# A change to a kernel

A Trainium2 kernel in raw Bass. Each change is traced through the code before it is run; then its result is given, and at the end why.

## The inputs

The reference program's inputs, by name, type and shape:

~~~text
x: float32 [32, 128, 128]
ctx_768: float32 [32, 120, 96]
g_xattn: float32 [2]
g_ffn: float32 [2]
L0_xattn_Wq: float32 [128, 128]
L0_xattn_bq: float32 [128]
L0_xattn_Wk: float32 [96, 128]
L0_xattn_bk: float32 [128]
L0_xattn_Wv: float32 [96, 128]
L0_xattn_bv: float32 [128]
L0_xattn_Wo: float32 [128, 128]
L0_xattn_bo: float32 [128]
L0_ffn_gate_w: float32 [64, 128]
L0_ffn_gate_bias: float32 [64]
L0_ffn_eg_w: float32 [64, 64, 128]
L0_ffn_eu_w: float32 [64, 64, 128]
L0_ffn_ed_w: float32 [64, 128, 64]
L0_ffn_sg_w: float32 [128, 128]
L0_ffn_su_w: float32 [128, 128]
L0_ffn_sd_w: float32 [128, 128]
L1_xattn_Wq: float32 [128, 1024]
L1_xattn_Wk: float32 [96, 1024]
L1_xattn_Wv: float32 [96, 1024]
L1_xattn_Wo: float32 [1024, 128]
L1_xattn_bo: float32 [128]
L1_ffn_g1: float32 [128]
L1_ffn_g2: float32 [128]
L1_ffn_w_down: float32 [128, 64]
L1_ffn_wq: float32 [64, 64]
L1_ffn_wk: float32 [64, 64]
L1_ffn_wv: float32 [64, 64]
L1_ffn_w_up: float32 [64, 128]
L1_ffn_router_w: float32 [128, 8]
L1_ffn_w1: float32 [8, 128, 256]
L1_ffn_w2: float32 [8, 256, 128]
L1_ffn_w3: float32 [8, 128, 256]
~~~

## The kernel

This version passes the check below. Parts that the changes do not touch are left out, as marked.

~~~python
from contextlib import ExitStack, contextmanager
import numpy as np
import concourse.bass as bass
from concourse import mybir
F32 = mybir.dt.float32
F32R = mybir.dt.float32r
F16 = mybir.dt.float16
BF16 = mybir.dt.bfloat16
I32 = mybir.dt.int32
ALU = mybir.AluOpType
ACT = mybir.ActivationFunctionType
AX = mybir.AxisListType
P = 128
NB = 32
NQ = NB // 4
D = 128
DC = 96
NKV = 120
H = 16
HG = 4
# ... lines 21 to 24 left out
C_DH = 64
# ... lines 26 to 30 left out
def wait(eng, sem, count):
    if isinstance(count, int) and count <= 0:
        return
    eng.wait_ge(sem, count)
@contextmanager
def stepped(eng, start, end, step):
    with eng.Fori(start // step, end // step) as k:
        yield k * step
def absent(base, k, items):
    return isinstance(base, int) and not 0 <= base + k < items
def keep_high(eng, high, x):
    return eng.tensor_copy(high.bitcast(F32R), x)
def keep_low(eng, low, x, high):
    return eng.tensor_tensor(low.bitcast(F32R), x, high, ALU.subtract)
def split_product(pe, out, w, x, start=True, stop=True):
    pe.matmul(out, w[0].bitcast(F32R), x[0].bitcast(F32R), start=start, stop=False)
    pe.matmul(out, w[1].bitcast(F32R), x[0].bitcast(F32R), start=False, stop=False)
    return pe.matmul(out, w[0].bitcast(F32R), x[1].bitcast(F32R), start=False, stop=stop)
def build(nc, x, ctxT, gx, gf, w, consts, out, stop_after=99):
    top = ExitStack()
    with top:
        def sb(name, shape, dt=F32, ctx=top):
            return ctx.enter_context(nc.sbuf_tensor(name, shape, dt))
        in_use = []
        def sem(name):
            in_use.append(nc.alloc_semaphore(name))
            return in_use[-1]
# ... lines 58 to 61 left out
        bank = [top.enter_context(nc.psum_tensor(f"bank{i}", [P, 512], F32)) for i in range(8)]
        X = sb("X", [P, NB, D])
        XC = sb("XC", [P, NB, D])
        stat = sb("stat", [P, 4, NB])
        ident = sb("ident", [P, P])
# ... lines 67 to 73 left out
        small = {}
# ... lines 75 to 77 left out
        for name, shape in (("a_wq", [D, D]), ("a_wk", [DC, D]), ("a_wv", [DC, D]),
                            ("a_bq", [D, 1]), ("a_bk", [D, 1]), ("a_bvc", [D, 1]), ("a_wo", [D, D]), ("a_gate", [D, E0]),
                            ("sgT", [D, D]), ("suT", [D, D]), ("sdT", [D, D]),
                            ("c_wv", [DC, H * C_DH]), ("g1", [D, 1]), ("g2", [D, 1]),
                            ("d_down", [D, LAT]), ("d_q", [LAT, LAT]), ("d_k", [LAT, LAT]),
                            ("d_v", [LAT, LAT]), ("d_router", [D, E1])):
# ... lines 84 to 87 left out
        mT = sb("mT", [DC, H, D])
# ... lines 89 to 132 left out
            def _(pool):
                pool.memset(d_up8[:], 0.0).then_inc(s_zrow, 1)
                pool.memset(ones[:], 1.0)
                pool.wait_ge(s_load, all_loads)
                pool.tensor_copy(ident16[:], ident[:])
                pool.tensor_copy(identh[:], ident[:])
                pool.tensor_copy(causal16[:], causal[:].unsqueeze(1).broadcast_to([P, HG, P]))
            @block.scalar
            def _(act):
                act.wait_ge(s_load, all_loads)
                act.activation(tg[:], gates[:], ACT.Tanh).then_inc(s_tg, 1)
                for g in range(NG):
                    act.wait_ge(s_mt, g + 1)
                    act.activation(mT[:, HG * g:HG * g + HG, :], bank[g][0:DC, :].rearrange("p (h d) -> p h d", h=HG),
                                   ACT.Copy, scale=C_DH ** -0.5)
            @block.tensor
            def _(pe):
                pe.wait_ge(s_load, all_loads)
                for g in range(NG):
                    for j in range(HG):
                        h = HG * g + j
                        last = pe.matmul(bank[g][0:DC, j * D:(j + 1) * D], wkT[:, h, :], wqT[:, h, :],
                                         start=True, stop=True)
                    last.then_inc(s_mt, 1)
            @block.vector
            def _(dve):
                dve.wait_ge(s_tg, 1)
                dve.tensor_scalar(small["a_wo"][:], small["a_wo"][:], tg[:, 0:1], None, ALU.mult)
                dve.tensor_scalar(a_wo8[:], a_wo8[:], tg[0:64, 0:1], None, ALU.mult)
                dve.tensor_scalar(c_wo[:], c_wo[:], tg[:, 1:2], None, ALU.mult)
                dve.tensor_scalar(bo0[:], bo0[:], tg[:, 0:1], None, ALU.mult)
                dve.tensor_scalar(bo1[:], bo1[:], tg[:, 1:2], None, ALU.mult)
                dve.tensor_scalar(small["a_bq"][:], small["a_bq"][:], A_SCALE, None, ALU.mult)
        prep.close()
        def stats(tag, bias=None, second=False, src=X):
            s_v = sem(tag + "_dve")
            s_sq = sem(tag + "_squared")
            s_rs = sem(tag + "_rstd")
            s_exp = sem(tag + "_exponent_set")
# ... lines 172 to 203 left out
                def _(act):
                    if not rms_only:
                        act.wait_ge(s_v, 3)
                    act.activation(sq[:], XC[:], ACT.Square).then_inc(s_sq, 1)
                    if second:
                        act.wait_ge(s_v, 6)
                        act.activation(sq[:], XC[:], ACT.Square).then_inc(s_sq, 1)
# ... lines 211 to 221 left out
        class Norm:
# ... lines 223 to 230 left out
            def scale(self, dve, q, u):
                wait(dve, self.s_turned, q - 1)
                dve.tensor_tensor(self.xn[u][:], XC[:, bass.ds(q * 4, 4), :],
                                  stat[:, 3, bass.ds(q * 4, 4)].unsqueeze(2).broadcast_to([P, 4, D]),
                                  ALU.mult).then_inc(self.s_scaled, 1)
# ... lines 236 to 249 left out
        def over_quads(eng, body):
            body(0, 0)
            body(1, 1)
            with stepped(eng, 2, NQ, 2) as q:
                body(q, 0)
                body(q + 1, 1)
        def attend(tag, ctx, QT, KT, V, nk, wo, raw, dst):
            clamp = raw is not None
            qs = [[sb(f"{tag}_qs_{part}{i}", [P, P], ctx=ctx) for part in ("high", "low")] for i in range(2)]
            ks = [[sb(f"{tag}_ks_{part}{i}", [P, nk], ctx=ctx) for part in ("high", "low")] for i in range(2)]
            kd = [[sb(f"{tag}_kd_{part}{i}", [P, HG, nk], ctx=ctx) for part in ("high", "low")] for i in range(2)]
            vh = [sb(f"{tag}_vh{i}", [nk, H, P], ctx=ctx) for i in range(2)]
            prob = [sb(f"{tag}_prob{i}", [P, HG, nk], ctx=ctx) for i in range(8)]
            probT = [sb(f"{tag}_probT{i}", [nk, HG * P], ctx=ctx) for i in range(2)]
            negmax = sb(tag + "_negmax", [P, 4, HG], ctx=ctx)
            shift = sb(tag + "_shift", [P, 4, HG], ctx=ctx)
            floor = sb(tag + "_floor", [P, 4, HG], ctx=ctx)
            low = sb(tag + "_low", [P, 1], ctx=ctx)
            recip = [sb(f"{tag}_recip{i}", [64, 2 * P], ctx=ctx) for i in range(2)]
            headT = [sb(f"{tag}_headT{i}", [64, 2 * P], ctx=ctx) for i in range(2)]
            score_b, turn_b, out_b = bank[0:4], bank[4:6], bank[6:8]
# ... lines 271 to 275 left out
            s_score = sem(tag + "_scores")
            s_max = sem(tag + "_rowmax")
            s_shift = sem(tag + "_shift_ready")
            s_exp = sem(tag + "_exp")
            s_floor = sem(tag + "_floor_done")
            s_turn = sem(tag + "_probs_turned")
            s_copied = sem(tag + "_probs_copied")
            s_pv = sem(tag + "_pv")
            s_recip = sem(tag + "_recip_ready")
            s_head = sem(tag + "_heads_ready")
            s_y = sem(tag + "_projected")
# ... lines 287 to 289 left out
            def at(bb, k):
                return bb + k // NG, k % NG, (k // NG) % 2
# ... lines 292 to 296 left out
            with nc.Block() as block:
                @block.gpsimd
                def _(pool):
# ... lines 300 to 323 left out
                    def slot(bb, j):
                        b, g, u = at(bb, j)
                        if g == 1 and not absent(bb, j // 4 + 1, NB):
                            spread(b + 1, 1 - u)
                        if g == 2:
                            spread_values(b, u)
                    pipeline_b(pool, slot, 0)
                @block.tensor
                def _(pe):
                    pe.wait_ge(s_clear, 2)
                    def slot(bb, j):
# ... lines 335 to 388 left out
                def _(act):
                    act.wait_ge(s_low, 1)
                    def slot(bb, j):
                        if not absent(bb, (j - 5) // 4, NB) and (clamp or (j - 5) % 2 == 1):
                            copy_probs(act, bb, j - 5)
                        if not absent(bb, j // 4, NB):
# ... lines 395 to 401 left out
                            for h in range(HG):
                                acc = raw[:, bass.ds(n * 4 + h, 1)] if clamp else None
                                i = act.activation(prob[j % 8][:, h, :], score_b[g][:, h * nk:(h + 1) * nk], ACT.Exp,
                                                   bias=shift[:, g, h:h + 1], accum_out=acc)
# ... lines 406 to 408 left out
                def _(dve):
# ... lines 410 to 414 left out
                    def slot(bb, j):
# ... lines 416 to 455 left out
        def pipeline_b(eng, slot, tail):
            for bb in (0, 2):
                for j in range(8):
                    slot(bb, j)
            with stepped(eng, 4, NB - 2, 2) as bb:
                for j in range(8):
                    slot(bb, j)
            for j in range(8 + tail):
                slot(NB - 2, j)
# ... lines 465 to 468 left out
                def _(sp):
                    sp.dma_start(out.rearrange("b t d -> t b d"), X[:]).then_inc(s_dump, 16)
                    sp.wait_ge(s_dump, 16)
        stats("a_stat", bias=bo0)
        att = ExitStack()
# ... lines 474 to 479 left out
        own = ExitStack()
        norm = Norm("a", own, bank[0:2])
        cs = [sb(f"a_cs{i}", [DC, 4, NKV], ctx=own) for i in range(2)]
        s_cs = [sem(f"a_ctx_loaded{i}") for i in range(2)]
        s_kq = sem("a_qk_products")
        s_v = sem("a_v_product")
        s_qcopy = sem("a_q_copied")
        s_kcopy = sem("a_k_copied")
        s_vcopy = sem("a_v_copied")
        s_mean = sem("a_context_summed")
        with nc.Block() as block:
            @block.sync
            def _(sp):
                def body(q, u):
                    wait(sp, s_v, q - 1)
                    wait(sp, s_mean, q - 1)
                    sp.dma_start(cs[u][:], ctxT[bass.ds(q * 4, 4)].rearrange("b e t -> e b t")).then_inc(s_cs[u], 16)
                over_quads(sp, body)
# ... lines 498 to 515 left out
            def _(act):
                def body(q, u):
                    norm.copy(act, q, u)
                    act.wait_ge(norm.s_used, q + 1)
                    act.activation(QT[:, bass.ds(q * 512, 512)], bank[2][:], ACT.Identity, scale=A_SCALE,
                                   bias=small["a_bq"][:, 0:1]).then_inc(s_qcopy, 1)
                over_quads(act, body)
# ... lines 523 to 536 left out
        own = ExitStack()
        attend("a_att", own, QT, KT, V, NKV, a_wo8, raw, Y)
        own.close()
        own = ExitStack()
# ... lines 541 to 550 left out
        with nc.Block() as block:
# ... lines 552 to 566 left out
            def _(act):
                act.wait_ge(s_vm, 1)
                act.activation(vmeanT[:], bank[1][:, 0:NB], ACT.Identity, scale=1.0 / NKV,
                               bias=small["a_bvc"][:, 0:1]).then_inc(s_vmc, 1)
# ... lines 571 to 587 left out
        def experts(tag, XT, combT, nrows, wg, wu, wd, sel, units, start_from_zero, YT):
# ... lines 589 to 591 left out
            wgs = [[sb(f"{tag}_wg_{part}{i}", [P, 512], ctx=own) for part in ("high", "low")] for i in range(2)]
            wus = [[sb(f"{tag}_wu_{part}{i}", [P, 512], ctx=own) for part in ("high", "low")] for i in range(2)]
            wds = [[sb(f"{tag}_wd_{part}{i}", [P, 512], ctx=own) for part in ("high", "low")] for i in range(2)]
# ... lines 595 to 608 left out
            s_wh = sem(tag + "_weights_high")
            s_wl = sem(tag + "_weights_split")
# ... lines 611 to 614 left out
            s_y = sem(tag + "_summed")
# ... lines 616 to 631 left out
            with nc.Block() as block:
                @block.sync
                def _(sp):
                    def group(gr, wb):
# ... lines 636 to 638 left out
                        for dst, src in ((whole[0], wg), (whole[1], wu)):
                            sp.dma_start(dst[:], src[:, bass.ds(gr * 512, 512)]).then_inc(s_w[wb], 16)
# ... lines 641 to 643 left out
                        sp.dma_start(sels[wb][:], sel[:, bass.ds(gr * 512, 512)]).then_inc(s_w[wb], 16)
# ... lines 645 to 649 left out
                def high_weights(dve, gr, wb, k):
# ... lines 651 to 653 left out
                    keep_high(dve, (wgs, wus, wds)[k][wb][0][:], whole[k][:]).then_inc(s_wh, 1)
                def low_weights(pool, gr, wb, k):
                    t = (wgs, wus, wds)[k][wb]
                    pool.wait_ge(s_wh, gr * 3 + k + 1)
                    keep_low(pool, t[1][:], whole[k][:], t[0][:]).then_inc(s_wl, 1)
                @block.gpsimd
                def _(pool):
# ... lines 661 to 664 left out
                    def pair(gr, c, wb, before, prepare=False):
                        for j in range(8):
# ... lines 667 to 669 left out
                            keep_low(pool, hid_low[j % 4][:], hid[j % 2][:], hid_high[j % 4][:]).then_inc(s_h, 1)
# ... lines 671 to 674 left out
                def _(pe):
                    def down(gr, c, k, wb):
# ... lines 677 to 679 left out
                        if u == 0:
                            i = gr * 8 + c + k // 4
                            wait(pe, s_y, i - 1)
# ... lines 683 to 685 left out
                    def pair(gr, c, wb, before, prepare=False):
                        for j in range(8):
# ... lines 688 to 690 left out
                            if j == 0 and isinstance(c, int) and c == 0:
                                pe.wait_ge(s_w[wb], (gr - wb) * 32 + 64)
                                pe.wait_ge(s_wl, gr * 3 + 3)
# ... lines 694 to 711 left out
                def _(act):
                    def pair(gr, c, wb, before, prepare=False):
                        for j in range(8):
                            n = unit(gr, c, j)
                            act.wait_ge(s_g, n + 1)
                            wait(act, s_gu, n - 1)
                            act.activation(act_s[j % 2][:], gate_b[j % 2][:], ACT.Silu).then_inc(s_silu, 1)
                    walk(act, pair)
                @block.vector
                def _(dve):
                    def add(gr, c, k):
# ... lines 723 to 728 left out
                        dve.tensor_tensor(y, down_b[(k // 4) % 2][:], y, ALU.add).then_inc(s_y, 1)
                    def pair(gr, c, wb, before, prepare=False):
                        for j in range(8):
# ... lines 732 to 735 left out
                            dve.tensor_tensor(gu[j % 2][:], up_b[j % 2][:], act_s[j % 2][:], ALU.mult).then_inc(s_gu, 1)
# ... lines 737 to 739 left out
                            dve.tensor_tensor(hid[j % 2][:], comb_b[j % 2][:], gu[j % 2][:], ALU.mult).then_inc(s_p, 1)
                            dve.wait_ge(s_p, n + 1)
                            wait(dve, s_d, n - 3)
                            keep_high(dve, hid_high[j % 4][:], hid[j % 2][:]).then_inc(s_hh, 1)
# ... lines 744 to 754 left out
        def add_experts(tag, YT, gate, store):
# ... lines 756 to 761 left out
            with nc.Block() as block:
                @block.scalar
                def _(act):
                    def body(q, u):
                        wait(act, s_t, q - 1)
                        act.activation(ys[u][:], YT[:, bass.ds(q * 512, 512)], ACT.Copy,
                                       scale=gate).then_inc(s_ys, 1)
                    over_quads(act, body)
                @block.tensor
                def _(pe):
                    def body(q, u):
                        pe.wait_ge(s_ys, q + 1)
                        wait(pe, s_x, q - 1)
                        for j in range(4):
                            t = pe.transpose(bank[u][:, j * P:(j + 1) * P], ys[u][:, j * P:(j + 1) * P], ident[:])
                        t.then_inc(s_t, 1)
                    over_quads(pe, body)
                @block.vector
                def _(dve):
                    def body(q, u):
                        dve.wait_ge(s_t, q + 1)
                        d = X[:, bass.ds(q * 4, 4), :].rearrange("p b d -> p (b d)")
                        dve.tensor_tensor(d, bank[u][:], d, ALU.add).then_inc(s_x, 1)
                    over_quads(dve, body)
                if store:
                    @block.sync
                    def _(sp):
                        def body(q, u):
                            sp.wait_ge(s_x, q + 1)
                            sp.dma_start(out[bass.ds(q * 4, 4)].rearrange("b t d -> t b d"),
                                         X[:, bass.ds(q * 4, 4), :]).then_inc(s_st, 16)
                        over_quads(sp, body)
                        sp.wait_ge(s_st, 16 * NQ)
            own.close()
        BIG = 1e30
        def pad_top(pool, t, first, total, last_sem):
# ... lines 798 to 800 left out
        def route(tag, ctx, XT, combT, norm, gateT, ne, logits_to_scores, keep_store):
            s_logit = sem(tag + "_logits")
            s_xhigh = sem(tag + "_xt_high")
# ... lines 804 to 815 left out
            with nc.Block() as block:
                dve_scores, act_scores, pool_setup = logits_to_scores(router_b, s_logit, finish_comb)
                @block.gpsimd
                def _(pool):
# ... lines 820 to 823 left out
                    def body(q, u):
                        pool.wait_ge(s_xhigh, q + 1)
                        chunk = bass.ds(q * 512, 512)
                        keep_low(pool, XT[1][:, chunk], norm.xs[u][:], XT[0][:, chunk]).then_inc(s_xt, 1)
                    over_quads(pool, body)
                @block.tensor
                def _(pe):
                    def router(q, u):
                        norm.turn(pe, q, u)
                        pe.wait_ge(norm.s_xs, q + 1)
# ... lines 834 to 854 left out
                def _(act):
                    def body(q, u):
                        act.wait_ge(norm.s_turned, q + 1)
                        wait(act, s_xt, q - 1)
                        wait(act, s_logit, q - 1)
                        kw = {} if norm.gain is None else {"scale": norm.gain[:, 0:1]}
                        act.activation(norm.xs[u][:], norm.banks[u][:], ACT.Copy, **kw).then_inc(norm.s_xs, 1)
                        act_scores(act, q, u)
                    over_quads(act, body)
                @block.vector
                def _(dve):
                    def early(q, u):
                        norm.scale(dve, q, u)
                        dve.wait_ge(norm.s_xs, q + 1)
                        keep_high(dve, XT[0][:, bass.ds(q * 512, 512)], norm.xs[u][:]).then_inc(s_xhigh, 1)
                        dve_scores(dve, q, u)
                    def late(q, u):
                        dve.wait_ge(s_ct, q + 1)
                        dve.tensor_copy(combT[:, bass.ds(q * 512, 512)], cbank[u]).then_inc(s_cc, 1)
# ... lines 874 to 896 left out
        XT = [sb(f"b_XT_{part}", [P, NB * P], ctx=moe) for part in ("high", "low")]
        YT = sb("b_YT", [P, NB * P], ctx=moe)
        combT = sb("b_combT", [P, NB * P], F16, ctx=moe)
        own = ExitStack()
        norm = Norm("b", own, bank[0:2])
# ... lines 902 to 916 left out
        def b_scores(router_b, s_logit, finish_comb):
            def dve_scores(dve, q, u):
# ... lines 919 to 941 left out
                chain(dve.tensor_tensor(cw[:], cw[:], ms[:, :, 0:E0], ALU.mult))
                chain(dve.tensor_reduce(ssum[:], cw[:], AX.X, ALU.add))
                chain(dve.tensor_scalar(ssum[:], ssum[:], 1e-8, 1.0 / COMB_UP, ALU.add, ALU.mult))
                dve.reciprocal(ssum[:], ssum[:]).then_inc(s_rc, 1)
                dve.wait_ge(s_rc, q + 1)
                dve.tensor_tensor(cw[:], cw[:], ssum[:].unsqueeze(2).broadcast_to([P, 4, E0]), ALU.mult).then_inc(s_cwd, 1)
# ... lines 948 to 960 left out
        route("b_route", own, XT, combT, norm, small["a_gate"], E0, b_scores, None)
        own.close()
        own = ExitStack()
# ... lines 964 to 967 left out
        sh_w = [[sb(f"sh_w{i}_{part}", [P, P], ctx=own) for part in ("high", "low")] for i in range(3)]
# ... lines 969 to 977 left out
        with nc.Block() as block:
            @block.gpsimd
            def _(pool):
                for k, name in enumerate(("sgT", "suT", "sdT")):
                    pool.wait_ge(s_swh, k + 1)
                    keep_low(pool, sh_w[k][1][:], small[name][:], sh_w[k][0][:]).then_inc(s_swl, 1)
                def body(q, u):
                    pool.wait_ge(s_shhh, q + 1)
                    wait(pool, s_sd, q - 1)
                    keep_low(pool, s_hid_low[u][:], s_hid[u][:], s_hid_high[u][:]).then_inc(s_shh, 1)
                over_quads(pool, body)
            @block.tensor
            def _(pe):
                def first(q, u):
                    wait(pe, s_shp, q - 1)
                    x_parts = [t[:, bass.ds(q * 512, 512)] for t in XT]
                    split_product(pe, bank[u][:], [t[:] for t in sh_w[0]], x_parts)
                    split_product(pe, bank[2 + u][:], [t[:] for t in sh_w[1]], x_parts).then_inc(s_sg, 1)
                def second(q, u):
                    pe.wait_ge(s_shh, q + 1)
                    wait(pe, s_sy, q - 1)
                    split_product(pe, bank[4 + u][:], [t[:] for t in sh_w[2]],
                                  (s_hid_high[u][:], s_hid_low[u][:])).then_inc(s_sd, 1)
                pe.wait_ge(s_swl, 3)
                first(0, 0)
                first(1, 1)
                second(0, 0)
                with stepped(pe, 2, NQ, 2) as q:
                    first(q, 0)
                    second(q - 1, 1)
                    first(q + 1, 1)
                    second(q, 0)
                second(NQ - 1, 1)
            @block.scalar
            def _(act):
                def body(q, u):
                    act.wait_ge(s_sg, q + 1)
                    wait(act, s_shp, q - 1)
                    act.activation(s_silu_t[u][:], bank[u][:], ACT.Silu).then_inc(s_ss, 1)
                over_quads(act, body)
            @block.vector
            def _(dve):
                for k, name in enumerate(("sgT", "suT", "sdT")):
                    keep_high(dve, sh_w[k][0][:], small[name][:]).then_inc(s_swh, 1)
                def body(q, u):
                    dve.wait_ge(s_ss, q + 1)
                    wait(dve, s_shh, q - 1)
                    dve.tensor_tensor(s_hid[u][:], bank[2 + u][:], s_silu_t[u][:], ALU.mult).then_inc(s_shp, 1)
                    dve.wait_ge(s_shp, q + 1)
                    wait(dve, s_sd, q - 1)
                    keep_high(dve, s_hid_high[u][:], s_hid[u][:]).then_inc(s_shhh, 1)
                    dve.wait_ge(s_sd, q + 1)
                    dve.tensor_copy(YT[:, bass.ds(q * 512, 512)], bank[4 + u][:]).then_inc(s_sy, 1)
                over_quads(dve, body)
        own.close()
        experts("b_moe", XT, combT, P, w["b_wgT"], w["b_wuT"], w["b_wdT"], consts["sel0"], E0 * I0 // P, False, YT)
        add_experts("b_add", YT, tg[:, 2:3], False)
        moe.close()
        renew_semaphores()
        if stop_after == 2:
# ... lines 1038 to 1101 stand in the diff
                body(1, 1)
                with stepped(sp, 2, NB, 2) as b:
                    body(b, 0)
# ... lines 1105 to 1143 stand in the diff
                        if g == 0:
# ... lines 1145 to 1262 stand in the diff
            return dump()
        stats("d_stat", second=True)
        Z = XC
        att = ExitStack()
        QT = sb("d_QT", [P, NB * P], ctx=att)
        KT = sb("d_KT", [P, NB * P], ctx=att)
        V = sb("d_V", [P, NB * P], ctx=att)
        own = ExitStack()
        norm = Norm("d", own, bank[0:2], gain=small["g1"])
        wrot = sb("d_wrot", [LAT, 4, P], ctx=own)
        lat = [sb(f"d_lat{i}", [LAT, 512], ctx=own) for i in range(2)]
        part = [sb(f"d_part{i}", [P, 4, 512], ctx=own) for i in range(2)]
        s_wrot = sem("d_wrot_ready")
        s_v0 = sem("d_values_cleared")
        s_latp = sem("d_latent")
        s_lat = sem("d_latent_copied")
        s_rot = sem("d_rope_products")
        s_part = sem("d_rope_parts")
        s_sum = sem("d_rope_summed")
        s_v = sem("d_values")
        s_vcopy = sem("d_values_copied")
        with nc.Block() as block:
            @block.gpsimd
            def _(pool):
                pool.memset(V[:], 0.0).then_inc(s_v0, 1)
                pool.memset(wrot[:], 0.0).then_inc(s_wrot, 1)
                pool.wait_ge(s_wrot, 1)
                for k, name in enumerate(("d_q", "d_k")):
                    src = small[name][:].rearrange("p (h i two) -> p h i two", h=H, two=2)
                    dst = wrot[:, 2 * k, :].rearrange("p (h i two) -> p h i two", h=H, two=2)
                    turned = wrot[:, 2 * k + 1, :].rearrange("p (h i two) -> p h i two", h=H, two=2)
                    pool.tensor_copy(dst[:, :, 0:2, :], src)
                    pool.tensor_copy(turned[:, :, 0:2, 0], src[:, :, :, 1])
                    i = pool.tensor_copy(turned[:, :, 0:2, 1], src[:, :, :, 0])
                i.then_inc(s_wrot, 1)
                def body(q, u):
                    pool.wait_ge(s_part, q + 1)
                    pool.tensor_tensor(QT[:, bass.ds(q * 512, 512)], part[u][:, 0, :], part[u][:, 1, :], ALU.add)
                    pool.tensor_tensor(KT[:, bass.ds(q * 512, 512)], part[u][:, 2, :], part[u][:, 3, :],
                                       ALU.add).then_inc(s_sum, 1)
                over_quads(pool, body)
            @block.tensor
            def _(pe):
                pe.wait_ge(s_wrot, 2)
                def body(q, u):
                    norm.turn(pe, q, u)
                    pe.wait_ge(norm.s_xs, q + 1)
                    wait(pe, s_lat, q)
                    pe.matmul(bank[2][0:LAT, :], small["d_down"][:], norm.xs[u][:], start=True,
                              stop=True).then_inc(norm.s_used, 1)
                    pe.wait_ge(s_lat, q + 1)
                    wait(pe, s_vcopy, q)
                    for j in range(4):
                        t = pe.matmul(bank[3][:, j * LAT:(j + 1) * LAT], lat[u][:, j * P:(j + 1) * P],
                                      small["d_v"][:], start=True, stop=True)
                    t.then_inc(s_v, 1)
                    wait(pe, s_part, q)
                    for k in range(4):
                        t = pe.matmul(bank[4 + k][:], wrot[:, k, :], lat[u][:], start=True, stop=True)
                    t.then_inc(s_rot, 1)
                over_quads(pe, body)
            @block.scalar
            def _(act):
                act.wait_ge(s_v0, 1)
                def body(q, u):
                    norm.copy(act, q, u)
                    act.wait_ge(norm.s_used, q + 1)
                    wait(act, s_rot, q - 1)
                    act.activation(lat[u][:], bank[2][0:LAT, :], ACT.Copy).then_inc(s_lat, 1)
                    act.wait_ge(s_v, q + 1)
                    act.activation(V[:, bass.ds(q * 512, 512)].rearrange("p (b h v) -> p b h v", b=4, h=H)[:, :, :, 0:4],
                                   bank[3][:, 0:4 * LAT].rearrange("p (b h v) -> p b h v", b=4, h=H),
                                   ACT.Copy).then_inc(s_vcopy, 1)
                over_quads(act, body)
            @block.vector
            def _(dve):
                def body(q, u):
                    norm.scale(dve, q, u)
                    dve.wait_ge(s_rot, q + 1)
                    wait(dve, s_sum, q - 1)
                    for k in range(4):
                        t = dve.tensor_tensor(part[u][:, k, :].rearrange("p (b t) -> p b t", b=4),
                                              bank[4 + k][:].rearrange("p (b t) -> p b t", b=4),
                                              rope[:, k, :].unsqueeze(1).broadcast_to([P, 4, P]), ALU.mult)
                    t.then_inc(s_part, 1)
                over_quads(dve, body)
        own.close()
        own = ExitStack()
        attend("dt", own, QT, KT, V, P, d_up8, None, Z)
        own.close()
        att.close()
        stats("e_stat", src=XC)
        moe = ExitStack()
        XT = [sb(f"e_XT_{part}", [P, NB * P], ctx=moe) for part in ("high", "low")]
        YT = sb("e_YT", [P, NB * P], ctx=moe)
        combT = sb("e_combT", [P, NB * P], F16, ctx=moe)
        own = ExitStack()
        norm = Norm("e", own, bank[0:2], gain=small["g2"])
# ... lines 1361 to 1374 left out
        def e_scores(router_b, s_logit, finish_comb):
            def dve_scores(dve, q, u):
# ... lines 1377 to 1380 left out
                dve.tensor_reduce(mx[:], logits, AX.X, ALU.max).then_inc(s_mx, 1)
# ... lines 1382 to 1400 left out
                dve.tensor_tensor(ew[:], ew[:], es[:].unsqueeze(2).broadcast_to([P, 4, E1]), ALU.mult).then_inc(s_ewd, 1)
                dve.wait_ge(s_ewd, q + 1)
                finish_comb(dve, chain, ew[:], q, u)
            def act_scores(act, q, u):
                act.wait_ge(s_lg, q + 1)
                wait(act, s_ev, (q - 2) * E_STEPS + 3)
                act.activation(ex[u][:], lg[u][:], ACT.Exp).then_inc(s_ex, 1)
# ... lines 1408 to 1414 left out
        with nc.Block() as block:
            @block.vector
            def _(dve):
                dve.scalar_tensor_tensor(X[:].rearrange("p b d -> p (b d)"), Z[:].rearrange("p b d -> p (b d)"),
                                         tg[:, 3:4], X[:].rearrange("p b d -> p (b d)"), ALU.mult,
                                         ALU.add).then_inc(s_res, 1)
# ... lines 1421 to 1482 left out
~~~

## The check

Each version is built for the chip and then run in the instruction-level simulator with its race detector on. The run must end, and the outputs must be finite and agree with the reference within bounds. A version can fail by a data race, a semaphore race, a deadlock, NaN or inf, wrong values, a read of memory that it has not written, or a refusal by the build. The simulator fills memory that was never written with NaN and refuses most reads of bytes that still belong to an earlier tile. The race detector takes semaphore waits and drains, with what follows from them, as order. Queue order serves between TensorE's matmuls and transposes, except in the row-tile case below; on another engine it does not order a compute instruction's write after an earlier compute instruction's read, whatever the distance. It also counts as data races, when nothing orders them, two engines on one PSUM bank and 32-partition quadrant, reads included; two matmuls from different row tiles of one tiling mode into one bank and quadrant; and two Pool instructions in which different Q7 cores both read or both write the same 16 partitions, the cores being counted from each operand's start partition. A wait on an engine's compute instruction covers its earlier compute instructions. Most reads of SBUF or PSUM bytes last written under another tensor's name are refused, padding included.

## Change 1, to the kernel above

~~~diff
--- before.py
+++ after.py
@@ -1038,64 +1038,91 @@
             return dump()
         stats("c_stat", bias=bo1)
         att = ExitStack()
-        XT = sb("c_XT", [P, NB * P], ctx=att)
+        XT = [sb(f"c_XT_{part}", [P, NB * P], ctx=att) for part in ("high", "low")]
         own = ExitStack()
         norm = Norm("cn", own, bank[0:2])
+        s_xhigh = sem("cn_high")
         with nc.Block() as block:
             @block.tensor
             def _(pe):
                 over_quads(pe, lambda q, u: norm.turn(pe, q, u))
-            @block.vector
-            def _(dve):
-                over_quads(dve, lambda q, u: norm.scale(dve, q, u))
             @block.scalar
             def _(act):
                 def body(q, u):
                     act.wait_ge(norm.s_turned, q + 1)
-                    act.activation(XT[:, bass.ds(q * 512, 512)], bank[u][:], ACT.Copy).then_inc(norm.s_xs, 1)
+                    act.activation(XT[0][:, bass.ds(q * 512, 512)].bitcast(F32R), bank[u][:], ACT.Copy).then_inc(s_xhigh, 1)
                 over_quads(act, body)
+            @block.vector
+            def _(dve):
+                def low(q, u):
+                    dve.wait_ge(s_xhigh, q + 1)
+                    chunk = bass.ds(q * 512, 512)
+                    keep_low(dve, XT[1][:, chunk], bank[u][:], XT[0][:, chunk]).then_inc(norm.s_xs, 1)
+                norm.scale(dve, 0, 0)
+                norm.scale(dve, 1, 1)
+                low(0, 0)
+                with stepped(dve, 2, NQ, 2) as q:
+                    norm.scale(dve, q, 0)
+                    low(q - 1, 1)
+                    norm.scale(dve, q + 1, 1)
+                    low(q, 0)
+                low(NQ - 1, 1)
         own.close()
         own = ExitStack()
+        def parts(name, shape, count=None):
+            if count is None:
+                return [sb(f"{name}_{part}", shape, ctx=own) for part in ("high", "low")]
+            return [parts(f"{name}{i}", shape) for i in range(count)]
+        mp = parts("c_m", [DC, H, D])
+        wvp = parts("c_wvp", [DC, H * C_DH])
         cs = [sb(f"c_cs{i}", [DC, NKV], ctx=own) for i in range(2)]
-        xs = [sb(f"c_xs{i}", [P, P], ctx=own) for i in range(2)]
-        ts = [sb(f"c_ts{i}", [P, HG * NKV], ctx=own) for i in range(2)]
-        vs = [sb(f"c_vs{i}", [NKV, H, C_DH + 1], ctx=own) for i in range(2)]
-        prob = [sb(f"c_prob{i}", [P, HG, NKV], ctx=own) for i in range(4)]
+        csp = parts("c_csp", [DC, NKV], 2)
+        xs = parts("c_xs", [P, P], 2)
+        ts = parts("c_ts", [P, HG * NKV], 2)
+        vs = [sb(f"c_vs{i}", [NKV, H, P], ctx=own) for i in range(2)]
+        prob = [sb(f"c_prob{i}", [P, HG, NKV], ctx=own) for i in range(8)]
         probT = [sb(f"c_probT{i}", [NKV, HG * P], ctx=own) for i in range(2)]
-        shift = sb("c_shift", [P, 4, HG], ctx=own)
-        recip = sb("c_recip", [P, 2, HG], ctx=own)
-        on = [sb(f"c_on{i}", [P, H * C_DH], ctx=own) for i in range(2)]
+        shift = sb("c_shift", [P, 8, HG], ctx=own)
+        sums = sb("c_sums", [P, 8, HG], ctx=own)
+        recip = sb("c_recip", [P, 8, HG], ctx=own)
         oT = [sb(f"c_oT{i}", [P, 8, P], ctx=own) for i in range(2)]
         key_b, side_b, score_b, turn_b, out_b = bank[0], bank[1], bank[2:4], bank[4:6], bank[6:8]
         s_cs = [sem(f"c_ctx_loaded{i}") for i in range(2)]
+        s_wh = sem("c_weights_high")
+        s_wl = sem("c_weights_split")
+        s_ch = sem("c_ctx_high")
+        s_cl = sem("c_ctx_split")
         s_xs = sem("c_xs_placed")
         s_key = sem("c_keys")
-        s_kcopy = sem("c_keys_copied")
+        s_kh = sem("c_keys_high")
+        s_kcopy = sem("c_keys_split")
         s_score = sem("c_scores")
         s_shift = sem("c_shift_ready")
         s_exp = sem("c_exp")
+        s_recip = sem("c_recip_ready")
+        s_norm = sem("c_probs_normed")
         s_turn = sem("c_probs_turned")
         s_copied = sem("c_probs_copied")
         s_v = sem("c_values")
         s_vcopy = sem("c_values_copied")
+        s_vzero = sem("c_values_cleared")
         s_pv = sem("c_pv")
-        s_recip = sem("c_recip_ready")
-        s_norm = sem("c_heads_normed")
-        s_ot = sem("c_heads_turned")
         s_ocopy = sem("c_heads_copied")
         s_y = sem("c_projected")
         s_add = sem("c_added")
-        s_vones = sem("c_ones_set")
         def at(bb, k):
             return bb + k // NG, k % NG, (k // NG) % 2
         def here(bb, k):
             return not absent(bb, k // 4, NB)
+        def value_columns(t, half):
+            first = t[:].rearrange("p h c -> p (h c)")[:, half * 8 * P:half * 8 * P + C_DH]
+            first = first.unsqueeze(1).unsqueeze(1)
+            return bass.AP(first.tensor, first.offset, [list(first.ap[0]), [2 * P, 4], [P + C_DH, 2], [1, C_DH]])
         with nc.Block() as block:
             @block.sync
             def _(sp):
                 def body(b, u):
-                    wait(sp, s_key, b * 4 - 4)
-                    wait(sp, s_v, b * 2 - 2)
+                    wait(sp, s_cl, b - 1)
                     sp.dma_start(cs[u][:], ctxT[b] if isinstance(b, int) else
                                  ctxT[bass.ds(b, 1)].rearrange("b e t -> e (b t)")).then_inc(s_cs[u], 16)
                 body(0, 0)
@@ -1105,39 +1132,55 @@
                     body(b + 1, 1)
             @block.gpsimd
             def _(pool):
+                pool.wait_ge(s_wh, 1)
+                keep_low(pool, mp[1][:], mT[:], mp[0][:])
+                keep_low(pool, wvp[1][:], small["c_wv"][:], wvp[0][:]).then_inc(s_wl, 1)
                 for u in range(2):
-                    i = pool.memset(vs[u][:, :, C_DH:C_DH + 1], 1.0)
-                i.then_inc(s_vones, 1)
-                def body(b, u):
+                    i = pool.memset(vs[u][:], 0.0)
+                i.then_inc(s_vzero, 1)
+                def place_tokens(b, u):
                     wait(pool, s_score, b * 4 - 4)
-                    pool.tensor_copy(xs[u][:], XT[:, bass.ds(b * P, P)]).then_inc(s_xs, 1)
-                body(0, 0)
-                body(1, 1)
-                with stepped(pool, 2, NB, 2) as b:
-                    body(b, 0)
-                    body(b + 1, 1)
+                    for part in range(2):
+                        i = pool.tensor_copy(xs[u][part][:].bitcast(F32R), XT[part][:, bass.ds(b * P, P)])
+                    i.then_inc(s_xs, 1)
+                def low_context(b, u):
+                    pool.wait_ge(s_ch, b + 1)
+                    keep_low(pool, csp[u][1][:], cs[u][:], csp[u][0][:]).then_inc(s_cl, 1)
+                low_context(0, 0)
+                place_tokens(0, 0)
+                def slot(bb, j):
+                    if here(bb, j - 3):
+                        n = bb * 4 + (j - 3)
+                        k = (j - 3) % 8
+                        pool.wait_ge(s_recip, n + 1)
+                        pool.tensor_tensor(prob[k][:], prob[k][:],
+                                           recip[:, k, :].unsqueeze(2).broadcast_to([P, HG, NKV]),
+                                           ALU.mult).then_inc(s_norm, 1)
+                    if j % 4 == 2 and here(bb, j + 4):
+                        b, g, u = at(bb, j + 4)
+                        low_context(b, u)
+                        place_tokens(b, u)
+                pipeline_b(pool, slot, 3)
             @block.tensor
             def _(pe):
+                pe.wait_ge(s_wl, 1)
                 def values(b, u, half):
-                    wait(pe, s_ocopy, b * 2 - 4 + half)
                     wait(pe, s_vcopy, b * 2 + half)
-                    pe.matmul(side_b[0:NKV, :], cs[u][:], small["c_wv"][:, half * 512:(half + 1) * 512],
-                              start=True, stop=True).then_inc(s_v, 1)
+                    if half == 1:
+                        wait(pe, s_add, b - 2)
+                    split_product(pe, side_b[0:NKV, :], [t[:] for t in csp[u]],
+                                  [t[:, half * 512:(half + 1) * 512] for t in wvp]).then_inc(s_v, 1)
                 def slot(bb, j):
                     if here(bb, j):
                         b, g, u = at(bb, j)
                         n = bb * 4 + j
                         if g == 0:
-                            pe.wait_ge(s_cs[u], (b - u) * 8 + 16)
+                            pe.wait_ge(s_cl, b + 1)
                         wait(pe, s_kcopy, n)
                         for h in range(HG):
-                            t = pe.matmul(key_b[:, h * NKV:(h + 1) * NKV], mT[:, g * HG + h, :], cs[u][:],
-                                          start=True, stop=True)
+                            t = split_product(pe, key_b[:, h * NKV:(h + 1) * NKV], [m[:, g * HG + h, :] for m in mp],
+                                              [c[:] for c in csp[u]])
                         t.then_inc(s_key, 1)
-                        if g == 0:
-                            values(b, u, 0)
-                        if g == 2:
-                            values(b, u, 1)
                     if here(bb, j - 1):
                         b, g, u = at(bb, j - 1)
                         n = bb * 4 + (j - 1)
@@ -1145,118 +1188,123 @@
                             pe.wait_ge(s_xs, b + 1)
                         pe.wait_ge(s_kcopy, n + 1)
                         wait(pe, s_exp, n - 1)
-                        pe.matmul(score_b[g % 2][:, 0:HG * NKV], xs[u][:], ts[g % 2][:], start=True,
-                                  stop=True).then_inc(s_score, 1)
-                    if here(bb, j - 4):
-                        b, g, u = at(bb, j - 4)
-                        n = bb * 4 + (j - 4)
-                        pe.wait_ge(s_exp, n + 1)
-                        wait(pe, s_copied, n - 1)
-                        for h in range(HG):
-                            t = pe.transpose(turn_b[g % 2][0:NKV, h * P:(h + 1) * P], prob[g][:, h, :], ident[:])
-                        t.then_inc(s_turn, 1)
+                        split_product(pe, score_b[g % 2][:, 0:HG * NKV], [t[:] for t in xs[u]],
+                                      [t[:] for t in ts[g % 2]]).then_inc(s_score, 1)
                     if here(bb, j - 5):
                         b, g, u = at(bb, j - 5)
                         n = bb * 4 + (j - 5)
+                        pe.wait_ge(s_norm, n + 1)
+                        wait(pe, s_copied, n - 1)
+                        for h in range(HG):
+                            t = pe.transpose(turn_b[g % 2][0:NKV, h * P:(h + 1) * P], prob[(j - 5) % 8][:, h, :],
+                                             ident[:])
+                        t.then_inc(s_turn, 1)
+                    if here(bb, j - 7):
+                        b, g, u = at(bb, j - 7)
+                        n = bb * 4 + (j - 7)
+                        half = g // 2
                         pe.wait_ge(s_copied, n + 1)
-                        pe.wait_ge(s_vcopy, b * 2 + 1 + g // 2)
-                        wait(pe, s_norm, n - 1)
+                        if g % 2 == 0:
+                            pe.wait_ge(s_vcopy, b * 2 + 1 + half)
+                            wait(pe, s_ocopy, b * 2 - 1 + half)
                         for h in range(HG):
-                            t = pe.matmul(out_b[g % 2][:, h * (C_DH + 1):(h + 1) * (C_DH + 1)],
-                                          probT[g % 2][:, h * P:(h + 1) * P], vs[u][:, g * HG + h, :],
-                                          start=True, stop=True)
+                            pair = (g % 2) * 2 + h // 2
+                            t = pe.matmul(out_b[half][:, pair * P:(pair + 1) * P], vs[u][:, g * HG + h, :],
+                                          probT[g % 2][:, h * P:(h + 1) * P], start=(h % 2 == 0), stop=(h % 2 == 1))
                         t.then_inc(s_pv, 1)
-                    if (j - 8) % 2 == 1 and here(bb, j - 8):
-                        b, g, u = at(bb, j - 8)
-                        half = g // 2
-                        pe.wait_ge(s_norm, b * 4 + 2 + 2 * half)
-                        if half == 0:
-                            wait(pe, s_add, b)
+                    if j % 4 in (0, 3) and here(bb, j):
+                        b, g, u = at(bb, j)
+                        values(b, u, g // 2)
+                    if (j - 10) % 4 == 3 and here(bb, j - 10):
+                        b, g, u = at(bb, j - 10)
+                        pe.wait_ge(s_ocopy, b * 2 + 2)
+                        if isinstance(b, int) and b >= NB - 3:
+                            pe.wait_ge(s_vcopy, NB * 2)
+                            if b > NB - 3:
+                                pe.wait_ge(s_add, b)
                         else:
-                            pe.wait_ge(s_ocopy, b * 2 + 1)
-                        if not (isinstance(b, int) and b >= NB - 2):
-                            pe.wait_ge(s_vcopy, b * 2 + 5 + half)
-                        for k in range(4):
-                            t = pe.transpose(side_b[:, k * P:(k + 1) * P],
-                                             on[u][:, (half * 4 + k) * P:(half * 4 + k + 1) * P], ident[:])
-                        t.then_inc(s_ot, 1)
-                    if (j - 9) % 4 == 3 and here(bb, j - 9):
-                        b, g, u = at(bb, j - 9)
-                        pe.wait_ge(s_ocopy, b * 2 + 2)
-                        if not (isinstance(b, int) and b >= NB - 3):
                             pe.wait_ge(s_vcopy, b * 2 + 7)
                         for k in range(8):
                             t = pe.matmul(side_b[:, 0:D], oT[u][:, k, :], c_wo[:, k, :], start=(k == 0), stop=(k == 7))
                         t.then_inc(s_y, 1)
-                pipeline_b(pe, slot, 9)
+                pipeline_b(pe, slot, 10)
             @block.scalar
             def _(act):
-                act.wait_ge(s_vones, 1)
-                def copy_values(b, u, half):
-                    act.wait_ge(s_v, b * 2 + 1 + half)
-                    wait(act, s_pv, b * 4 - 4)
-                    act.activation(vs[u][:, half * 8:half * 8 + 8, 0:C_DH],
-                                   side_b[0:NKV, :].rearrange("p (h v) -> p h v", h=8), ACT.Copy).then_inc(s_vcopy, 1)
+                act.wait_ge(s_vzero, 1)
                 def slot(bb, j):
-                    if here(bb, j) and j % 4 in (0, 2):
-                        b, g, u = at(bb, j)
-                        copy_values(b, u, g // 2)
+                    if j % 4 in (0, 1) and here(bb, j - 1):
+                        b, g, u = at(bb, j - 1)
+                        half = g // 2
+                        act.wait_ge(s_v, b * 2 + 1 + half)
+                        wait(act, s_pv, b * 4 - 6 + 2 * half)
+                        act.activation(value_columns(vs[u], half),
+                                       side_b[0:NKV, :].rearrange("p (r s v) -> p r s v", r=4, s=2),
+                                       ACT.Copy).then_inc(s_vcopy, 1)
+                    if here(bb, j - 6):
+                        b, g, u = at(bb, j - 6)
+                        n = bb * 4 + (j - 6)
+                        act.wait_ge(s_turn, n + 1)
+                        wait(act, s_pv, n - 1)
+                        act.activation(probT[g % 2][:], turn_b[g % 2][0:NKV, :], ACT.Copy).then_inc(s_copied, 1)
                     if here(bb, j - 1):
                         b, g, u = at(bb, j - 1)
                         n = bb * 4 + (j - 1)
+                        k = (j - 1) % 8
                         act.wait_ge(s_shift, n + 1)
-                        wait(act, s_turn, n - 3)
+                        wait(act, s_turn, n - 7)
                         for h in range(HG):
-                            i = act.activation(prob[g][:, h, :], score_b[g % 2][:, h * NKV:(h + 1) * NKV], ACT.Exp,
-                                               bias=shift[:, g, h:h + 1])
+                            i = act.activation(prob[k][:, h, :], score_b[g % 2][:, h * NKV:(h + 1) * NKV], ACT.Exp,
+                                               bias=shift[:, k, h:h + 1], accum_out=sums[:, k, h:h + 1])
                         i.then_inc(s_exp, 1)
-                    if here(bb, j - 4):
-                        b, g, u = at(bb, j - 4)
-                        n = bb * 4 + (j - 4)
-                        act.wait_ge(s_turn, n + 1)
-                        wait(act, s_pv, n - 1)
-                        act.activation(probT[g % 2][:], turn_b[g % 2][0:NKV, :], ACT.Copy).then_inc(s_copied, 1)
-                pipeline_b(act, slot, 4)
+                pipeline_b(act, slot, 6)
             @block.vector
             def _(dve):
+                keep_high(dve, mp[0][:], mT[:])
+                keep_high(dve, wvp[0][:], small["c_wv"][:]).then_inc(s_wh, 1)
+                def high_context(b, u):
+                    dve.wait_ge(s_cs[u], (b - u) * 8 + 16)
+                    wait(dve, s_v, b * 2 - 2)
+                    keep_high(dve, csp[u][0][:], cs[u][:]).then_inc(s_ch, 1)
+                high_context(0, 0)
                 def slot(bb, j):
                     if here(bb, j):
                         b, g, u = at(bb, j)
                         n = bb * 4 + j
                         dve.wait_ge(s_key, n + 1)
                         wait(dve, s_score, n - 1)
-                        dve.tensor_copy(ts[g % 2][:], key_b[:, 0:HG * NKV]).then_inc(s_kcopy, 1)
+                        keep_high(dve, ts[g % 2][0][:], key_b[:, 0:HG * NKV]).then_inc(s_kh, 1)
+                        dve.wait_ge(s_kh, n + 1)
+                        keep_low(dve, ts[g % 2][1][:], key_b[:, 0:HG * NKV], ts[g % 2][0][:]).then_inc(s_kcopy, 1)
+                    if (j - 11) % 4 == 3 and here(bb, j - 11):
+                        b, g, u = at(bb, j - 11)
+                        dve.wait_ge(s_y, b + 1)
+                        d = X[:, bass.ds(b, 1), :].rearrange("p b d -> p (b d)")
+                        dve.tensor_tensor(d, side_b[:, 0:D], d, ALU.add).then_inc(s_add, 1)
                     if here(bb, j - 1):
                         b, g, u = at(bb, j - 1)
                         n = bb * 4 + (j - 1)
                         dve.wait_ge(s_score, n + 1)
-                        wait(dve, s_exp, n - 3)
-                        dve.tensor_reduce(shift[:, g, :], score_b[g % 2][:, 0:HG * NKV].rearrange("p (h k) -> p h k", h=HG),
+                        wait(dve, s_exp, n - 7)
+                        dve.tensor_reduce(shift[:, (j - 1) % 8, :],
+                                          score_b[g % 2][:, 0:HG * NKV].rearrange("p (h k) -> p h k", h=HG),
                                           AX.X, ALU.max, negate=True).then_inc(s_shift, 1)
-                    if here(bb, j - 6):
-                        b, g, u = at(bb, j - 6)
-                        n = bb * 4 + (j - 6)
-                        dve.wait_ge(s_pv, n + 1)
-                        o = out_b[g % 2][:, 0:HG * (C_DH + 1)].rearrange("p (h v) -> p h v", h=HG)
-                        dve.reciprocal(recip[:, g % 2, :], o[:, :, C_DH]).then_inc(s_recip, 1)
-                        dve.wait_ge(s_recip, n + 1)
-                        wait(dve, s_ot, b * 2 - 3 + g // 2)
-                        dve.tensor_tensor(on[u][:, g * 256:(g + 1) * 256].rearrange("p (h v) -> p h v", h=HG),
-                                          o[:, :, 0:C_DH], recip[:, g % 2, :].unsqueeze(2).broadcast_to([P, HG, C_DH]),
-                                          ALU.mult).then_inc(s_norm, 1)
+                    if here(bb, j - 3):
+                        n = bb * 4 + (j - 3)
+                        k = (j - 3) % 8
+                        dve.wait_ge(s_exp, n + 1)
+                        wait(dve, s_norm, n - 7)
+                        dve.reciprocal(recip[:, k, :], sums[:, k, :]).then_inc(s_recip, 1)
                     if (j - 8) % 2 == 1 and here(bb, j - 8):
                         b, g, u = at(bb, j - 8)
                         half = g // 2
-                        dve.wait_ge(s_ot, b * 2 + 1 + half)
+                        dve.wait_ge(s_pv, b * 4 + 2 + 2 * half)
                         wait(dve, s_y, b - 1)
                         dve.tensor_copy(oT[u][:, half * 4:half * 4 + 4, :].rearrange("p k t -> p (k t)"),
-                                        side_b[:]).then_inc(s_ocopy, 1)
-                    if (j - 9) % 4 == 3 and here(bb, j - 9):
-                        b, g, u = at(bb, j - 9)
-                        dve.wait_ge(s_y, b + 1)
-                        d = X[:, bass.ds(b, 1), :].rearrange("p b d -> p (b d)")
-                        dve.tensor_tensor(d, side_b[:, 0:D], d, ALU.add).then_inc(s_add, 1)
-                pipeline_b(dve, slot, 9)
+                                        out_b[half][:]).then_inc(s_ocopy, 1)
+                    if j % 4 == 2 and here(bb, j + 4):
+                        b, g, u = at(bb, j + 4)
+                        high_context(b, u)
+                pipeline_b(dve, slot, 11)
         own.close()
         att.close()
         if stop_after == 3:
~~~

### Trace

1. The hunks in order.
 - XT becomes two [P, 4096] tensors. In the "cn" block ACT writes XT[0] as F32R and increments `s_xhigh`. DVE writes XT[1] and increments `norm.s_xs`. Banks 0 and 1.
 - Allocations: `mp`, `wvp`, `csp`, `xs` and `ts` become split pairs, `vs` becomes [NKV,16,128], `prob` has 8 slots, and `shift`, `sums` and `recip` have 8. `on` goes. New semaphores, and `value_columns`.
 - SP waits `s_cl`. Pool splits weights and context, zeroes `vs`, places tokens and multiplies `prob` by `recip`.
 - PE: split keys, values and scores, transposes at lag 5, PV at lag 7 into out_b[half], values at g 0 and 3, projection at lag 10.
 - ACT: value copy at lag 1, probT copy at lag 6, exp with `accum_out`. DVE: key split, add at lag 11, reduce, reciprocal, oT copy, high context.

2. The "cn" block. Does DVE deadlock? Its order is scale0, scale1, low0, then for q=2: scale2 (waits s_turned 1), low1, scale3 (s_turned 2), low2. low2 waits s_xhigh 3, which needs turn 2, which needs scale2, already issued. The body of `norm.turn` is left out; if it frees its bank by s_xs at q-1, then low0 is enough for turn 2. The last is low(7,1) after the loop. ACT and DVE both read bank[u], but `dve.wait_ge(s_xhigh, q + 1)` separates them, and ACT's next read of that bank follows a turn that s_xs released. No cycle and no collision.

3. Rounding of matmul operands. XT[0] is written through `.bitcast(F32R)`, and `xs` is rewritten through it. `mp`, `wvp`, `csp` and `ts` come from keep_high and keep_low. `vs`, `probT`, `oT` and `c_wo` feed plain fp32 matmuls. Every split_product operand has an F32R writer.

4. Space. att is 32 KiB. own is mp 16, wvp 8, cs and csp about 2.8, xs 2, ts 7.5, vs 16, prob 15, probT 4, oT 8, so about 79 KiB. With X and XC the sum is about 143 KiB. The left-out permanent tensors cannot be totalled; nothing printed brings them near the remaining 65 KiB.

5. Context buffers. Does cs get overwritten early? DMA b waits s_cl b-1, so low(b-2) is done, and that one followed high(b-2) by s_ch. csp: high(b) waits s_v 2b-2, which is values(b-2,1), issued after keys 4(b-2)+3 on PE, so it covers every csp read. s_cs: b=2 waits 16+16=32. xs: place(b) waits s_score 4b-4, the last score of b-2. All exact.

6. Keys and scores. Key n waits kcopy n; ts high n waits s_score n-1, and low waits s_kh n+1. Score n waits kcopy n+1 and exp n-1, so the bank of n-2 is free for both ACT and DVE, since exp follows the shift. In one key bank each head's three matmuls finish before the next head's start clears the bits, so no partial sum is lost.

7. Eight-slot buffers. bb is even, so bb*4 is a multiple of 8 and (j-1)%8 = n%8. shift n waits exp n-7. prob n waits s_turn n-7, which lies behind s_norm and s_recip, so the old `sums` and `prob` readers are finished. recip n waits s_norm n-7. Pool waits s_recip n+1, and the reciprocal waited s_exp n+1, so Pool's in-place multiply is also ordered after exp. The transpose waits s_norm n+1. No gap here.

8. Value layout. value_columns gives offsets 0, 192, 256, 448 and so on: head 2r at 256r+0, head 2r+1 at 256r+128+64. So even heads fill columns 0:64 and odd heads 64:128, the rest stays zero from `pool.memset(vs[u][:], 0.0)`, and ACT waits s_vzero. half*8*P is head 8. The pattern stays in a 2048-element row and partitions step once per row over 120. The source view (r s v) matches in order. The explicit `bass.AP` takes tensor, offset and step/count pairs.

9. PV accumulation. For h=0 start is set, h=1 adds onto the same 128 columns; h=2 starts the next pair. The Trainium skill's PSUM page says a start clears bits over the whole bank but not data, so a finished pair keeps its sum. Pair index (g%2)*2+h//2 with half*4 gives 128-row blocks of two heads, as c_wo[:, k, :] had before. Is zero padding a hazard through unwritten bytes? No, the memset covers all of vs.

10. out_b and oT reuse. PV at even g waits s_ocopy 2b-1+half, the same half of b-1. The oT copy waits s_pv 4b+2+2half and s_y b-1, the reader of b-2. probT copy n waits s_pv n-1. vs half copy waits s_pv 4b-6+2half: for b=2, half 0, count 2, which is g 0 and 1 of batch 0. Exact.

11. side_b, shared by values, projection and add. y(b) stands at slot 4b+13, between values(b+3,0) at 4b+12 and values(b+3,1) at 4b+15. y waits vcopy 2b+7, so the former is read out. The latter waits s_add (b+3)-2 = b+1, so add(b) is done. y(0): slot 13, vcopy 7. Last trips: y(28) waits 63; y(29) waits 64, with s_add 29 already required by values(31,1); y(30) and y(31) wait s_add 30 and 31. ACT and DVE reads are thus never together.

12. Deadlock over slots. PE slot s needs copy(s-1) (DVE s-1), exp(s-3) (ACT s-2), norm(s-5) (Pool s-2) and copied(s-7) (ACT s-1). Values at 4b wait for the copy of values(b-1,1), first in ACT slot 4b; ACT slot 4b-1 ends with exp(4b-2), fed by score in PE slot 4b-1. y at 4b+13 needs ACT's first operation in 4b+13, after exp(4b+11), fed in PE slot 4b+12. values at 4b+15 need add in DVE slot 4b+14, which wants only key 4b+14 and y. Key 4b needs low(b), Pool slot 4b-2, and high(b), DVE 4b-2, whose s_v comes from PE 4b-5. No backward edge.

13. First and last trips. high, low and place of 0 precede the slots; batch 1 comes at slot 2, batch 31 at tail j=2, and 32 is absent. Tails: Pool 3 reaches multiply 127, ACT 6 probT copy 127, PE 10 y(31) at j=17, DVE 11 add(31) at j=18. In the register loop (j-11) gives b=bb-3 or bb-2, at least 1, with u odd or even as it must be.

14. Engine legality. Pool touches only SBUF. All its operands start at partition 0, so its Q7 cores keep their partitions. `keep_low` on DVE has one PSUM input. K is 96, 120 or 128, so no 32- or 64-row tile appears in a shared bank.

15. Weighing. No fault was met in the printed lines. The riskiest access is the projection into side_b between two value halves. It is closed by `pe.wait_ge(s_vcopy, b * 2 + 7)` and by `wait(pe, s_add, b - 2)`. What remains is left-out lines: `norm.turn`, permanent space, and how the builder takes the hand-built AP. The forecast is a pass.

Verdict before the run: it passes the check (chance of passing: 87 in 100).

### Result

The version passed the check.

## Why change 1 passed

A near version deadlocked:

~~~text
DeadlockException: Deadlock detected!
simulate(): machine quiescent with 49 timeline(s) still parked — deadlock:
  core 0 I-10953: parked on SemWait { wait: SyncWait { sync_type: semaphore, id: 129, ant_name: Some("c_pv"), wait_mode: sem_ge_imm, wait_value: Some(4), wait_reg: None }, receive_overhead_ns: 8 }
  core 0 I-11393: parked on SemWait { wait: SyncWait { sync_type: semaphore, id: 116, ant_name: Some("c_keys"), wait_mode: sem_ge_imm, wait_value: Some(12), wait_reg: None }, receive_overhead_ns: 11 }
[cut]
~~~

From that version to this one:

~~~diff
--- before.py
+++ after.py
@@ -1237,5 +1237,5 @@
                         half = g // 2
                         act.wait_ge(s_v, b * 2 + 1 + half)
-                        wait(act, s_pv, b * 4 - 4)
+                        wait(act, s_pv, b * 4 - 6 + 2 * half)
                         act.activation(value_columns(vs[u], half),
                                        side_b[0:NKV, :].rearrange("p (r s v) -> p r s v", r=4, s=2),
~~~

The easiest place to break is ACT's value copy, which must not overwrite `vs[u]` early and must not wait for work queued behind itself. Half 0 of batch b is ACT's first operation in slot 4b+1. It overwrites heads 0 to 7, whose last reader is PV 4b-7, so `wait(act, s_pv, b * 4 - 6 + 2 * half)` asks exactly for that. PV 4b-7 stands in PE slot 4b and needs the probT copy from ACT slot 4b-1, which is already issued.

The near version waited `b * 4 - 4` for both halves. For b=2, half 0, that is `c_pv` at 4, the printed wait value. The fourth PV, n=3 in PE slot 10, waits `s_copied` 4. ACT makes that copy in slot 9, after the parked value copy, so the cycle closes. PE therefore never reaches the keys of slot 11, which fits the wait on `c_keys` at 12, likely DVE's for n=11. PE's own wait is in the cut part.

For half 1 both formulas give 4b-4. That copy sits in ACT slot 4b+4, after probT copy 4b-5 in slot 4b+1, so it is safe. The deciding rule comes from the code: an engine's queue cannot pass its own parked wait.

On a chip. No chip run of this version is shown, and a pass in the simulator leaves that open.

The trace in hindsight. The forecast was right. Step 10 decided data safety: count 2 for b=2, half 0 covers both PVs that read those heads. Step 12's list of edges omits the value copy's own `s_pv` wait, the one the near version deadlocked on, so "No backward edge" was not earned there, though it holds. Step 12 is also false in "wants only key 4b+14 and y": DVE slot 4b+14 also waits `s_score` for 4b+13, posted in PE slot 4b+13, and `s_kh` for 4b+15, its own. Step 15 ranked the projection into `side_b` first and did not name this wait. Steps 2 and 4 rested on left-out lines, `norm.turn` and the permanent tensors. The pass settles for the checker those two doubts and the hand-built `bass.AP`.

To carry over. When a software-pipelined queue is given new lags, trace each reuse wait to the instruction that meets it and check that its inputs do not come later on the waiting engine's own queue. Where an SBUF buffer is refilled by halves, count only the readers of that half.
